# A change to a kernel

A Trainium2 kernel in raw Bass. Each change is traced through the code before it is run; then its result is given, and at the end why.

## The inputs

From the reference program:

~~~python
kernel_name = 'mk_flamingo_gated_d2_seqx_r8_6e9c35'
~~~

The reference program's inputs, by name, type and shape:

~~~text
x: float32 [8, 128, 512]
ctx_4096: float32 [8, 128, 512]
mask_BxSxS2_bk0: bool [8, 128, 128]
g_xattn: float32 [2]
g_ffn: float32 [2]
L0_ffn_A_w: float32 [512, 512]
L0_ffn_B_w: float32 [512, 512]
L0_ffn_Wq_w: float32 [16, 512]
L0_ffn_keys: float32 [64, 16]
L1_xattn_position_bias: float32 [32, 128, 128]
L1_xattn_ln_weight: float32 [512]
L1_xattn_w_q: float32 [4096, 512]
L1_xattn_w_k: float32 [4096, 512]
L1_xattn_w_v: float32 [4096, 512]
L1_xattn_w_out: float32 [512, 4096]
L1_ffn_w1: int32 [5504, 64]
L1_ffn_s1: float32 [11008]
L1_ffn_w2: int32 [5504, 64]
L1_ffn_s2: float32 [11008]
L1_ffn_w3: int32 [5504, 64]
L1_ffn_s3: float32 [11008]
~~~

## The kernel

This version passes the check below. Parts that the changes do not touch are left out, as marked.

~~~python
from contextlib import ExitStack
import concourse.bass as bass
import concourse.mybir as mybir
F32 = mybir.dt.float32
F32R = mybir.dt.float32r
I32 = mybir.dt.int32
U8 = mybir.dt.uint8
ALU = mybir.AluOpType
ACT = mybir.ActivationFunctionType
AX = mybir.AxisListType
P = 128
B = 8
D = 512
DC = D // P
T = B * P
HALF = T // 2
HB = B // 2
NE, RANK, TOPK, RD = 64, 8, 16, 16
LORA_SCALE = 32 / TOPK
HEADS, DH = 32, 128
PAIRS = HEADS // 2
HID = 1376
HC = (HID + P - 1) // P
CHUNK = 2 * DC * P + D
SHIFTS = 10
EPS = 1e-5
FAR = 1e30
LOWEST = -3.0e38
TAKEN = -1.0e38
QK0, QK1, WV, WO = range(4)
BLK = 1024
(LN1_T, SIM, CONTEXT, LN2_T, ROUTE, EXPERTS, GATED_T, MIX, LN3_T) = range(9)
ORDER = [(LN1_T, 0), (LN1_T, 1), (SIM, 0), (SIM, 1), (CONTEXT, 0), (CONTEXT, 1), (LN2_T, 0), (ROUTE, 0),
         (LN2_T, 1), (ROUTE, 1), (EXPERTS, 0), (EXPERTS, 1), (GATED_T, 0), (GATED_T, 1), (MIX, 0),
         (MIX, 1), (LN3_T, 0), (LN3_T, 1)]
def gated_layers(nc, x, ctx, ctxT, mask, small, norm_w, wq_r, keysT, ab, weights, bias, words, scales, out):
    with ExitStack() as stack:
        def sb(name, shape, dt=F32):
            return stack.enter_context(nc.sbuf_tensor(name, shape, dt))
        def sem(name):
            return stack.enter_context(nc.semaphore(name))
        psum = stack.enter_context(nc.psum_tensor("psum", [P, 8, 512], F32))
        PS = [psum[:, i, :] for i in range(8)]
        X = sb("X", [P, B, D])
        XN = sb("XN", [P, B, D])
        xT_hi = sb("xT_hi", [P, DC, T], F32R)
        xT_lo = sb("xT_lo", [P, DC, T], F32R)
        cT_hi = sb("cT_hi", [P, DC, T], F32R)
        cT_lo = sb("cT_lo", [P, DC, T], F32R)
        RAW1 = sb("RAW1", [P, 4096])
        RAW2 = sb("RAW2", [P, 4096])
        R = sb("R", [P, 19456], F32R)
        ident = sb("ident", [P, P])
        par = sb("par", [P, 4])
        gate = sb("gate", [P, 4])
# ... lines 56 to 69 left out
        u_nmx = sb("u_nmx", [P, HB])
        u_sum = sb("u_sum", [P, HB])
        u_rs = sb("u_rs", [P, HB])
        def cut(t, at, *dims):
            n = 1
            for d in dims:
                n *= d
            v = t[:, at:at + n]
            if len(dims) == 2:
                v = v.rearrange("p (a b) -> p a b", a=dims[0])
            if len(dims) == 3:
                v = v.rearrange("p (a b c) -> p a b c", a=dims[0], b=dims[1])
            return v
# ... lines 83 to 88 left out
        def ab_part(half):
            def part(c):
                at = (8192, 12288)[c // 2] + 2048 * half + 1024 * (c % 2)
                return R[:, at:at + 1024]
            return part
        v_hi, v_lo = cut(R, 0, B, 256), cut(R, 2048, B, 256)
        at_hi, at_lo = cut(R, 4096, 2, T), cut(R, 6144, 2, T)
        w_hi = [R[:, 8192:9216], R[:, 12288:13312], R[:, 10240:11264], R[:, 14336:15360]]
        w_lo = [R[:, 9216:10240], R[:, 13312:14336], R[:, 11264:12288], R[:, 15360:16384]]
        q_hi, q_lo = R[:, 16384:16896], R[:, 16896:17408]
        kk = cut(R, 17408, HB, 2 * P)
        k_hi, k_lo = kk[:, :, 0:P], kk[:, :, P:2 * P]
        pT_hi, pT_lo = cut(R, 18432, HB, P), cut(R, 18944, HB, P)
        sc = psum[:, 3:5, :].rearrange("p k (a w) -> p (k a) w", a=2)
        def half(h):
            return range(HB * h, HB * h + HB)
        def out_bank(n):
            return 3 if n == B - 1 else 5 + (4 + n) % 3
        def hid_bank(t, m):
            return (2 * t + m + 1) % 4
# ... lines 109 to 113 left out
        S2 = cut(RAW2, 2048, HB, P)
        E = cut(RAW2, 2560, HB, P)
# ... lines 116 to 142 left out
        w_ready = [sem(f"w_ready{i}") for i in range(4)]
        qk_done, qk_hi_s, qk_lo_s = sem("qk_done"), sem("qk_hi"), sem("qk_lo")
        sc_done, bm_ready, bm_free = sem("sc_done"), sem("bm_ready"), sem("bm_free")
        bm_summed = sem("bm_summed")
        max_s, nmx_s, exp_s, rs_s, p_s = (sem(n) for n in ("max_s", "nmx_s", "exp_s", "rs_s", "p_s"))
        pt_done, pt_hi_s, pt_lo_s = sem("pt_done"), sem("pt_hi"), sem("pt_lo")
        pv_done, at_hi_s, at_lo_s = sem("pv_done"), sem("at_hi"), sem("at_lo")
        fill_done, v_hi_s, fill_free = sem("fill_done"), sem("v_hi"), sem("fill_free")
# ... lines 151 to 156 left out
        def grp(stage, b):
            return 1 + HB * ORDER.index((stage, b // HB)) + b % HB
# ... lines 159 to 190 left out
            def load_chunk(j):
                sp.dma_start(fw, words[j]).then_inc(ld_f, 16)
                sp.dma_start(fs, scales[j]).then_inc(ld_f, 16)
# ... lines 194 to 205 left out
        def _(pool):
# ... lines 207 to 211 left out
            def const_lows(first, hi, lo, raw):
                for c in range(DC):
                    pool.wait_ge(const_hi, first + c + 1)
                    pool.tensor_tensor(lo(c), raw(c), hi(c).bitcast(F32), ALU.subtract).then_inc(const_lo, 1)
            def inverse_root(n):
                for h in range(2):
                    o = slice(HB * h, HB * h + HB)
                    pool.wait_ge(stats_ready, 2 * n - 1 + h)
                    pool.tensor_tensor(rstd[:, o], vareps[:, o], mhalf[:, o], ALU.pow).then_inc(rstd_ready, 1)
# ... lines 221 to 226 left out
            def weight_lo(k, n):
                pool.wait_ge(w_hi_s[k], n + 1)
                pool.tensor_tensor(w_lo[k], RAW1[:, k * BLK:(k + 1) * BLK], w_hi[k].bitcast(F32),
                                   ALU.subtract).then_inc(w_ready[k], 1)
            weight_lo(WV, 0)
            weight_lo(QK0, 0)
# ... lines 233 to 240 left out
            def pair(i, more):
                pool.wait_ge(ld_bias, i * 16 + 16)
                for u in range(4):
                    h, t = u // 2, u % 2
                    pool.wait_ge(bm_free, i * 4 + (u + 1))
                    pool.tensor_tensor(bm[u % 2], madd[:, HB * t:HB * t + HB, :],
                                       bias_t[:, h:h + 1, :].broadcast_to([P, HB, P]),
                                       ALU.add).then_inc(bm_ready, 1)
                    if u < 2:
                        weight_lo((QK1, WO)[u], i)
                    elif more:
                        weight_lo((WV, QK0)[u - 2], i + 1)
# ... lines 253 to 255 left out
            def lows(n):
                pool.wait_ge(f13_hi, n + 1)
                pool.tensor_tensor(f_lo[:, 0:2 * DC * P], fd[:, 0:2 * DC * P],
                                   f_hi[:, 0:2 * DC * P].bitcast(F32), ALU.subtract).then_inc(f13_ready, 1)
                pool.wait_ge(f2_hi, n + 1)
                pool.tensor_tensor(f_lo[:, 2 * DC * P:CHUNK], fd[:, 2 * DC * P:CHUNK],
                                   f_hi[:, 2 * DC * P:CHUNK].bitcast(F32), ALU.subtract).then_inc(f2_ready, 1)
# ... lines 263 to 267 left out
        def _(act):
            def copy(o, i, **k):
                return act.activation(o, i, ACT.Copy, **k)
            act.wait_ge(ld_small, 48)
            act.activation(gate[:], par[:], ACT.Tanh).then_inc(gates_ready, 1)
            def normalise(n, h):
                act.wait_ge(nmr_ready, 2 * n - 1 + h)
                for b in range(HB * h, HB * h + HB):
                    act.activation(XN[:, b, :], X[:, b, :], ACT.Identity, bias=nmr[:, b:b + 1],
                                   scale=rstd[:, b:b + 1]).then_inc(xn_ready, 1)
            def hi_T(g, b, dst):
                act.wait_ge(filled, g + 1)
                copy(dst[:, :, b * P:(b + 1) * P], PS[g % 8].rearrange("p (c t) -> p c t", c=DC)
                     ).then_inc(hi0, 1)
# ... lines 282 to 310 left out
            for b in range(B):
                act.wait_ge(gate_max, b + 1)
                act.activation(eg[:, b, :], sc0[:, b, :], ACT.Exp, bias=negmax[:, b:b + 1]).then_inc(gate_exp, 1)
            for b in range(B):
                hi_T(grp(GATED_T, b), b, zT_hi)
            def weight_hi(k, n):
                act.wait_ge(ld_w[k], n * 16 + 16)
                copy(w_hi[k], RAW1[:, k * BLK:(k + 1) * BLK]).then_inc(w_hi_s[k], 1)
            weight_hi(WV, 0)
            weight_hi(QK0, 0)
# ... lines 321 to 324 left out
            def pair(i, more):
                def qk(u):
                    act.wait_ge(qk_done, i * 8 + (2 * u + 1))
                    copy(q_hi, PS[0]).then_inc(qk_hi_s, 1)
                    act.wait_ge(qk_done, i * 8 + (2 * u + 2))
                    copy(k_hi, PS[1].rearrange("p (a b) -> p a b", a=HB)).then_inc(qk_hi_s, 1)
                def value(n):
                    act.wait_ge(fill_done, i * 12 + (n + 1))
                    copy(v_hi[:, 2 * n:2 * n + 2, :], PS[5 + n % 3].rearrange("p (a b) -> p a b", a=2)
                         ).then_inc(v_hi_s, 1)
                def exps(u):
                    act.wait_ge(nmx_s, i * 4 + (u + 1))
                    for b in range(HB):
                        last = act.activation(E[:, b, :], S2[:, b, :], ACT.Exp, bias=u_nmx[:, b:b + 1],
                                              accum_out=u_sum[:, b:b + 1])
                    last.then_inc(exp_s, 1)
                def pT(u):
                    act.wait_ge(pt_done, i * 4 + (u + 1))
                    copy(pT_hi, PS[2].rearrange("p (a b) -> p a b", a=HB)).then_inc(pt_hi_s, 1)
                def attended(u):
                    act.wait_ge(pv_done, i * 4 + (u + 1))
                    copy(at_hi[:, u // 2, HALF * (u % 2):HALF * (u % 2) + HALF], PS[2]).then_inc(at_hi_s, 1)
                qk(0)
                value(0)
                value(1)
                exps(0)
                weight_hi(QK1, i)
                qk(1)
                pT(0)
                value(2)
                exps(1)
                attended(0)
                weight_hi(WO, i)
                qk(2)
                pT(1)
                value(3)
                exps(2)
                attended(1)
                if more:
                    weight_hi(WV, i + 1)
                qk(3)
                pT(2)
                attended(2)
                exps(3)
                if more:
                    weight_hi(QK0, i + 1)
                pT(3)
                attended(3)
            with act.Fori(0, PAIRS - 1) as i:
                pair(i, True)
            pair(PAIRS - 1, False)
            def split_13(n):
                act.wait_ge(deq_s, n * 7 + 7)
                copy(f_hi[:, 0:2 * DC * P], fd[:, 0:2 * DC * P]).then_inc(f13_hi, 1)
            def split_2(n):
                copy(f_hi[:, 2 * DC * P:CHUNK], fd[:, 2 * DC * P:CHUNK]).then_inc(f2_hi, 1)
            for h in range(2):
                normalise(4, h)
# ... lines 383 to 387 left out
            act.preload_act_table(ACT.Silu)
            def chunk(j, more):
                for t in range(2):
                    act.wait_ge(ab_done, j * 4 + (2 * t + 1))
                    act.activation(hbuf[t], PS[hid_bank(t, 0)], ACT.Silu).then_inc(silu_s, 1)
                    act.wait_ge(h_s, j * 2 + (t + 1))
                    copy(h_hi[:, HALF * t:HALF * t + HALF], hbuf[t]).then_inc(h_hi_s, 1)
                if more:
                    act.wait_ge(ab_done, j * 4 + 4)
                    split_13(j + 1)
                    act.wait_ge(o_done, j * 8 + 8)
                    split_2(j + 1)
# ... lines 400 to 403 left out
        def _(dve):
            own = [0]
            def step(ins):
                own[0] += 1
                return ins.then_inc(v0, 1)
            def settle():
                dve.wait_ge(v0, own[0])
            def sub(o, a, b):
                return dve.tensor_tensor(o, a, b.bitcast(F32), ALU.subtract)
            his = [0]
            def lo_T(g, b, hi, lo):
                his[0] += 1
                dve.wait_ge(hi0, his[0])
                sub(lo[:, :, b * P:(b + 1) * P], PS[g % 8].rearrange("p (c t) -> p c t", c=DC),
                    hi[:, :, b * P:(b + 1) * P]).then_inc(drained, 1)
            def norm_stats(h):
                o = slice(HB * h, HB * h + HB)
                for b in half(h):
                    step(dve.bn_stats(stat[:, b, :], X[:, b, :]))
                settle()
                for b in half(h):
                    step(dve.bn_aggr(mv[:, b, :], stat[:, b, :]))
                settle()
                dve.tensor_scalar(vareps[:, o], mv[:, o, 1], EPS, None, ALU.add).then_inc(stats_ready, 1)
            def norm_shift(n, h):
                o = slice(HB * h, HB * h + HB)
                dve.wait_ge(rstd_ready, 2 * n - 1 + h)
                dve.scalar_tensor_tensor(nmr[:, o], mv[:, o, 0], -1.0, rstd[:, o], ALU.mult, ALU.mult
                                         ).then_inc(nmr_ready, 1)
# ... lines 433 to 460 left out
            def add_in(g, b, k):
                dve.wait_ge(filled, g + 1)
                dve.scalar_tensor_tensor(X[:, b, :], PS[g % 8], gate[:, k:k + 1], X[:, b, :],
                                         ALU.mult, ALU.add).then_inc(drained, 1)
            def add_half_and_norm(stage, h, k, n):
                for b in half(h):
                    add_in(grp(stage, b), b, k)
                    if h == 1 and b == HB + 1:
                        norm_shift(n, 0)
                dve.wait_ge(drained, grp(stage, HB * h + HB - 1) + 1)
                norm_stats(h)
# ... lines 472 to 517 left out
            def rms_input(h):
                o = slice(HB * h, HB * h + HB)
                settle()
                step(dve.tensor_tensor(vareps[:, o], mv[:, o, 1], rstd[:, o], ALU.mult))
                settle()
                step(dve.tensor_tensor(vareps[:, o], vareps[:, o], rstd[:, o], ALU.mult))
                settle()
                dve.tensor_scalar(vareps[:, o], vareps[:, o], EPS, None, ALU.add).then_inc(rms_in, 1)
            def attention_input(h):
                for b in half(h):
                    dve.wait_ge(xn_ready, 2 * B + b + 1)
                    step(dve.scalar_tensor_tensor(X[:, b, :], XN[:, b, :], gate[:, 1:2], X[:, b, :],
                                                  ALU.mult, ALU.add))
                settle()
                dve.wait_ge(rms_ready, 1 + h)
                for b in half(h):
                    dve.scalar_tensor_tensor(XN[:, b, :], XN[:, b, :], rms[:, b:b + 1], nw, ALU.mult, ALU.mult
                                             ).then_inc(y_ready, 1)
# ... lines 536 to 555 left out
            settle()
            def dequantise(n):
                dve.wait_ge(ld_f, n * 32 + 32)
                W13 = slice(0, 2 * DC * P)
                w2 = fw[:, 2 * DC * P:CHUNK].rearrange("p (m r) -> p r m", r=4)
                for k in range(5):
                    part = fw[:, W13] if k == 0 else w2[:, k - 1, :]
                    s = CHUNK + 2 * k
                    dve.tensor_scalar(part, part, fw[:, s:s + 1], fw[:, s + 1:s + 2],
                                      ALU.logical_shift_left, ALU.arith_shift_right).then_inc(deq_s, 1)
                dve.wait_ge(deq_s, n * 7 + 5)
                dve.tensor_tensor(fd[:, W13], fw[:, W13], fs[:, W13], ALU.mult).then_inc(deq_s, 1)
                dve.tensor_tensor(fd[:, 2 * DC * P:CHUNK], fw[:, 2 * DC * P:CHUNK], fs[:, 2 * DC * P:CHUNK],
                                  ALU.mult).then_inc(deq_s, 1)
            def pair(i, more):
                def qk(u):
                    dve.wait_ge(qk_hi_s, i * 8 + (2 * u + 1))
                    sub(q_lo, PS[0], q_hi).then_inc(qk_lo_s, 1)
                    dve.wait_ge(qk_hi_s, i * 8 + (2 * u + 2))
                    sub(k_lo, PS[1].rearrange("p (a b) -> p a b", a=HB), k_hi).then_inc(qk_lo_s, 1)
                def value(n):
                    dve.wait_ge(v_hi_s, i * 4 + (n + 1))
                    sub(v_lo[:, 2 * n:2 * n + 2, :], PS[5 + n % 3].rearrange("p (a b) -> p a b", a=2),
                        v_hi[:, 2 * n:2 * n + 2, :]).then_inc(fill_free, 1)
                def maxima(u):
                    dve.wait_ge(sc_done, i * 4 + (u + 1))
                    dve.wait_ge(bm_ready, i * 4 + (u + 1))
                    dve.tensor_tensor(bm[u % 2], sc[:, :, P:2 * P], bm[u % 2], ALU.add).then_inc(bm_summed, 1)
                    dve.wait_ge(mask_ready, 1)
                    dve.wait_ge(bm_summed, i * 4 + (u + 1))
                    for b in range(HB):
                        dve.tensor_tensor_reduce(S2[:, b, :], sc[:, b, 0:P], bm[u % 2][:, b, :],
                                                 1.0, LOWEST, ALU.add, ALU.max, u_max[:, b:b + 1]
                                                 ).then_inc(max_s, 1)
                    dve.wait_ge(max_s, i * 16 + (4 * u + 4))
                    dve.tensor_scalar(u_nmx[:], u_max[:], -1.0, None, ALU.mult).then_inc(nmx_s, 1)
                    dve.sem_inc(bm_free, 1)
                def normed(u):
                    t = u % 2
                    dve.wait_ge(exp_s, i * 4 + (u + 1))
                    dve.reciprocal(u_rs[:], u_sum[:]).then_inc(rs_s, 1)
                    dve.wait_ge(rs_s, i * 8 + (2 * u + 1))
                    dve.tensor_tensor(u_rs[:], u_rs[:], keep[:, HB * t:HB * t + HB], ALU.mult).then_inc(rs_s, 1)
                    dve.wait_ge(rs_s, i * 8 + (2 * u + 2))
                    dve.tensor_tensor(E, E, u_rs[:].rearrange("p (a o) -> p a o", o=1).broadcast_to([P, HB, P]),
                                      ALU.mult).then_inc(p_s, 1)
                def pT(u):
                    dve.wait_ge(pt_hi_s, i * 4 + (u + 1))
                    sub(pT_lo, PS[2].rearrange("p (a b) -> p a b", a=HB), pT_hi).then_inc(pt_lo_s, 1)
                def attended(u):
                    at = slice(HALF * (u % 2), HALF * (u % 2) + HALF)
                    dve.wait_ge(at_hi_s, i * 4 + (u + 1))
                    sub(at_lo[:, u // 2, at], PS[2], at_hi[:, u // 2, at]).then_inc(at_lo_s, 1)
                def add_out(n):
                    dve.wait_ge(fill_done, i * 12 + (4 + n + 1))
                    dve.scalar_tensor_tensor(X[:, n, :], PS[out_bank(n)], gate[:, 1:2], X[:, n, :],
                                             ALU.mult, ALU.add).then_inc(fill_free, 1)
                qk(0)
                value(0)
                value(1)
                maxima(0)
                normed(0)
                qk(1)
                pT(0)
                value(2)
                maxima(1)
                attended(0)
                normed(1)
                qk(2)
                pT(1)
                value(3)
                maxima(2)
                attended(1)
                normed(2)
                qk(3)
                pT(2)
                attended(2)
                maxima(3)
                add_out(0)
                normed(3)
                if not more:
                    dequantise(0)
                for n in range(1, 4):
                    add_out(n)
                pT(3)
                attended(3)
                if not more:
                    dve.wait_ge(fill_free, 3 + i * 12 + 8)
                    norm_stats(0)
                for n in range(4, 8):
                    add_out(n)
                    if not more and n == 5:
                        norm_shift(4, 0)
            with dve.Fori(0, PAIRS - 1) as i:
                pair(i, True)
            pair(PAIRS - 1, False)
            dve.wait_ge(fill_free, 3 + 12 * PAIRS)
            norm_stats(1)
            for b in half(0):
# ... lines 655 to 658 left out
            def hidden(j, t):
                dve.wait_ge(silu_s, j * 2 + (t + 1))
                dve.wait_ge(ab_done, j * 4 + (2 * t + 2))
                dve.tensor_tensor(hbuf[t], PS[hid_bank(t, 1)], hbuf[t], ALU.mult).then_inc(h_s, 1)
            def hidden_lo(j, t):
                dve.wait_ge(h_hi_s, j * 2 + (t + 1))
                at = slice(HALF * t, HALF * t + HALF)
                sub(h_lo[:, at], hbuf[t], h_hi[:, at]).then_inc(h_lo_s, 1)
            def chunk(j, more):
                if more:
# ... lines 669 to 683 left out
        def _(pe):
            def split_mm(o, wh, wl, mh, ml, first, last):
                pe.matmul(o, wh, mh, start=first, stop=False)
                pe.matmul(o, wh, ml, start=False, stop=False)
                return pe.matmul(o, wl, mh, start=False, stop=last)
            def claim(g):
                if g >= 8:
                    pe.wait_ge(drained, g - 7)
                return PS[g % 8]
            def transpose_tile(g, b):
                ps = claim(g)
                for c in range(DC):
                    last = pe.transpose(ps[:, c * P:(c + 1) * P], XN[:, b, c * P:(c + 1) * P], ident[:])
                last.then_inc(filled, 1)
# ... lines 698 to 703 left out
            def product(g, ps, b, src_hi, src_lo, m_hi, m_lo):
                t = slice(b * P, (b + 1) * P)
                for c in range(DC):
                    last = split_mm(ps, src_hi[:, c, t], src_lo[:, c, t], m_hi(c), m_lo(c), c == 0, c == DC - 1)
                last.then_inc(filled, 1)
# ... lines 709 to 749 left out
            with pe.Fori(0, PAIRS) as i:
                def project(u, s):
                    hi, lo = (xT_hi, xT_lo) if s == 0 else (cT_hi, cT_lo)
                    t = slice(HALF * (u % 2), HALF * (u % 2) + HALF)
                    for c in range(DC):
                        w = slice((s * DC + c) * P, (s * DC + c + 1) * P)
                        last = split_mm(PS[s], w_hi[u // 2][:, w], w_lo[u // 2][:, w], hi[:, c, t], lo[:, c, t],
                                        c == 0, c == DC - 1)
                    last.then_inc(qk_done, 1)
                def values(n):
                    pe.wait_ge(fill_free, i * 12 + (n + 1))
                    for a in range(2):
                        t = slice((2 * n + a) * P, (2 * n + a + 1) * P)
                        for c in range(DC):
                            w = slice(c * 256, (c + 1) * 256)
                            last = split_mm(PS[5 + n % 3][:, a * 256:(a + 1) * 256], cT_hi[:, c, t], cT_lo[:, c, t],
                                            w_hi[WV][:, w], w_lo[WV][:, w], c == 0, c == DC - 1)
                    last.then_inc(fill_done, 1)
                def scores(u):
                    if u == 0:
                        pe.wait_ge(fill_free, i * 12 + 3)
                    pe.wait_ge(qk_lo_s, i * 8 + (2 * u + 2))
                    for b in range(HB):
                        t = slice(b * P, (b + 1) * P)
                        pe.matmul(sc[:, b, :], q_hi[:, t], kk[:, b, :], start=True, stop=False)
                        last = pe.matmul(sc[:, b, :], q_lo[:, t], kk[:, b, :], start=False, stop=True)
                    last.then_inc(sc_done, 1)
                def transpose_p(u):
                    pe.wait_ge(p_s, i * 4 + (u + 1))
                    if u > 0:
                        pe.wait_ge(at_lo_s, i * 4 + u)
                    for b in range(HB):
                        last = pe.transpose(PS[2][:, b * P:(b + 1) * P], E[:, b, :], ident[:])
                    last.then_inc(pt_done, 1)
                def attend(u):
                    pe.wait_ge(pt_lo_s, i * 4 + (u + 1))
                    if u < 2:
                        pe.wait_ge(fill_free, i * 12 + (3 + 2 * u + 2))
                    h = u // 2
                    for b in range(HB):
                        n = HB * (u % 2) + b
                        v = slice(h * DH, (h + 1) * DH)
                        last = split_mm(PS[2][:, b * P:(b + 1) * P], v_hi[:, n, v], v_lo[:, n, v],
                                        pT_hi[:, b, :], pT_lo[:, b, :], True, True)
                    last.then_inc(pv_done, 1)
                def project_out(n, h):
                    ps = PS[out_bank(n)]
                    if h == 0 and n < B - 1:
                        pe.wait_ge(fill_free, i * 12 + (4 + n + 1))
                    elif h == 0:
                        pe.wait_ge(max_s, i * 16 + 16)
                    t = slice(n * P, (n + 1) * P)
                    w = slice(h * D, (h + 1) * D)
                    last = split_mm(ps[:], at_hi[:, h, t], at_lo[:, h, t], w_hi[WO][:, w], w_lo[WO][:, w],
                                    h == 0, h == 1)
                    if h == 1:
                        last.then_inc(fill_done, 1)
                pe.wait_ge(w_ready[QK0], i + 1)
                project(0, 0)
                project(0, 1)
                pe.wait_ge(w_ready[WV], i + 1)
                values(0)
                values(1)
                scores(0)
                project(1, 0)
                project(1, 1)
                transpose_p(0)
                values(2)
                scores(1)
                attend(0)
                pe.wait_ge(w_ready[QK1], i + 1)
                project(2, 0)
                project(2, 1)
                transpose_p(1)
                values(3)
                scores(2)
                attend(1)
                project(3, 0)
                project(3, 1)
                transpose_p(2)
                pe.wait_ge(w_ready[WO], i + 1)
                project_out(0, 0)
                project_out(1, 0)
                attend(2)
                scores(3)
                project_out(2, 0)
                pe.wait_ge(at_lo_s, i * 4 + 3)
                for n in range(3):
                    project_out(n, 1)
                project_out(3, 0)
                project_out(3, 1)
                transpose_p(3)
                project_out(4, 0)
                project_out(5, 0)
                attend(3)
                project_out(6, 0)
                project_out(7, 0)
                pe.wait_ge(at_lo_s, i * 4 + 4)
                for n in range(4, 8):
                    project_out(n, 1)
            pe.wait_ge(fill_free, 3 + 12 * PAIRS)
            for b in half(0):
                pe.wait_ge(xn_ready, 3 * B + b + 1)
# ... lines 853 to 855 left out
            def hidden(j, t):
                at = slice(HALF * t, HALF * t + HALF)
                for m in range(2):
                    for c in range(DC):
                        w = slice((m * DC + c) * P, (m * DC + c + 1) * P)
                        last = split_mm(PS[hid_bank(t, m)], f_hi[:, w], f_lo[:, w], xT_hi[:, c, at],
                                        xT_lo[:, c, at], c == 0, c == DC - 1)
                    last.then_inc(ab_done, 1)
            def out(j):
                pe.wait_ge(f2_ready, j + 1)
                for n in range(B):
                    if n % HB == 0:
                        pe.wait_ge(h_lo_s, j * 2 + (n // HB + 1))
                    pe.wait_ge(o_free, j * 8 + (n + 1))
                    t = slice(n * P, (n + 1) * P)
                    w = slice(2 * DC * P, CHUNK)
                    split_mm(PS[4 + n % 4], h_hi[:, t], h_lo[:, t], f_hi[:, w], f_lo[:, w], True, True
                             ).then_inc(o_done, 1)
# ... lines 874 to 897 left out
        qk = np.stack([q[:, :, :, h], k[:, :, :, h]])
# ... lines 899 to 902 left out
    bias = a["L1_xattn_position_bias"].reshape(PAIRS, 2, P, P).transpose(0, 2, 1, 3)
    def spread(packed, s, rows, cols):
        n = np.arange(rows * cols).reshape(rows, cols)
        return packed[n // 128, n % 64].T, s[n // 64].T
    words = np.zeros((HC, P, CHUNK + SHIFTS), np.int32)
    scales = np.zeros((HC, P, CHUNK), np.float32)
    def hidden_chunks(m):
        m = np.pad(m, ((0, 0), (0, HC * P - HID)))
        return m.reshape(DC, P, HC, P).transpose(2, 1, 0, 3).reshape(HC, P, DC * P)
    for at, n in ((0, "1"), (DC * P, "3")):
# ... lines 913 to 931 left out
def kernel(**inputs):
    import numpy as np
    from concourse import bacc
    from concourse.bass_utils import run_bass_kernel_spmd
    arrays = _layouts(np, {k: np.asarray(v) for k, v in inputs.items()})
    nc = bacc.Bacc("TRN2", target_bir_lowering=False, num_devices=1)
    aps = {k: nc.dram_tensor(f"in_{k}", v.shape, mybir.dt.from_np(v.dtype), kind="ExternalInput").ap()
           for k, v in arrays.items()}
    out = nc.dram_tensor("out_x", (B, P, D), F32, kind="ExternalOutput").ap()
    gated_layers(nc, out=out, **aps)
    result = run_bass_kernel_spmd(nc, [{f"in_{k}": v for k, v in arrays.items()}], core_ids=[0])
    return result.results[0]["out_x"]
~~~

## The check

Each version is built for the chip and then run in the instruction-level simulator with its race detector on. The run must end, and the outputs must be finite and agree with the reference within bounds. A version can fail by a data race, a semaphore race, a deadlock, NaN or inf, wrong values, a read of memory that it has not written, or a refusal by the build. The simulator fills memory that was never written with NaN and refuses most reads of bytes that still belong to an earlier tile.

## Change 1, to the kernel above

~~~diff
--- before.py
+++ after.py
@@ -98,12 +98,19 @@
         q_hi, q_lo = R[:, 16384:16896], R[:, 16896:17408]
         kk = cut(R, 17408, HB, 2 * P)
         k_hi, k_lo = kk[:, :, 0:P], kk[:, :, P:2 * P]
-        pT_hi, pT_lo = cut(R, 18432, HB, P), cut(R, 18944, HB, P)
+        pp = cut(R, 18432, HB, 2 * P)
+        pT_hi, pT_lo = pp[:, :, 0:P], pp[:, :, P:2 * P]
         sc = psum[:, 3:5, :].rearrange("p k (a w) -> p (k a) w", a=2)
+        def unit(u):
+            return u % 2, u // 2
+        V_FILLS = {0: (0, 1), 2: (6, 7)}
+        O_FILLS = {1: range(2, 6), 3: range(8, 12)}
+        def fills(i, k, first):
+            return k + 1 if first and k < 2 else i * 12 + (k - 3)
+        def fill_bank(k, first):
+            return 5 + (k if first and k < 2 else k - 4) % 3
         def half(h):
             return range(HB * h, HB * h + HB)
-        def out_bank(n):
-            return 3 if n == B - 1 else 5 + (4 + n) % 3
         def hid_bank(t, m):
             return (2 * t + m + 1) % 4
         f_hi, f_lo = R[:, 8192:8192 + CHUNK], R[:, 8192 + CHUNK:8192 + 2 * CHUNK]
@@ -146,7 +153,8 @@
         bm_summed = sem("bm_summed")
         max_s, nmx_s, exp_s, rs_s, p_s = (sem(n) for n in ("max_s", "nmx_s", "exp_s", "rs_s", "p_s"))
         pt_done, pt_hi_s, pt_lo_s = sem("pt_done"), sem("pt_hi"), sem("pt_lo")
-        pv_done, at_hi_s, at_lo_s = sem("pv_done"), sem("at_hi"), sem("at_lo")
+        pv_done, pv_summed = sem("pv_done"), sem("pv_summed")
+        at_hi_s, at_lo_s = sem("at_hi"), sem("at_lo")
         fill_done, v_hi_s, fill_free = sem("fill_done"), sem("v_hi"), sem("fill_free")
         ld_f, deq_s, f13_hi, f13_ready, f2_hi, f2_ready = (
             sem(n) for n in ("ld_f", "deq_s", "f13_hi", "f13_ready", "f2_hi", "f2_ready"))
@@ -241,15 +249,17 @@
             def pair(i, more):
                 pool.wait_ge(ld_bias, i * 16 + 16)
                 for u in range(4):
-                    h, t = u // 2, u % 2
+                    h, t = unit(u)
                     pool.wait_ge(bm_free, i * 4 + (u + 1))
                     pool.tensor_tensor(bm[u % 2], madd[:, HB * t:HB * t + HB, :],
                                        bias_t[:, h:h + 1, :].broadcast_to([P, HB, P]),
                                        ALU.add).then_inc(bm_ready, 1)
-                    if u < 2:
-                        weight_lo((QK1, WO)[u], i)
-                    elif more:
-                        weight_lo((WV, QK0)[u - 2], i + 1)
+                    if u == 0:
+                        weight_lo(QK1, i)
+                weight_lo(WO, i)
+                if more:
+                    weight_lo(QK0, i + 1)
+                    weight_lo(WV, i + 1)
             with pool.Fori(0, PAIRS - 1) as i:
                 pair(i, True)
             pair(PAIRS - 1, False)
@@ -322,57 +332,55 @@
                 normalise(3, h)
             for b in range(B):
                 hi_T(grp(LN3_T, b), b, xT_hi)
-            def pair(i, more):
-                def qk(u):
+            def half_unit(i, u):
+                def pT():
+                    act.wait_ge(pt_done, i * 4 + u)
+                    copy(pT_hi, PS[2].rearrange("p (a b) -> p a b", a=HB)).then_inc(pt_hi_s, 1)
+                def attended():
+                    h, t = unit((u - 1) % 4)
+                    act.wait_ge(pv_summed, i * 4 + u)
+                    copy(at_hi[:, h, HALF * t:HALF * t + HALF].rearrange("p (a b) -> p a b", a=HB), E
+                         ).then_inc(at_hi_s, 1)
+                return pT, attended
+            def pair(i, first=False, last=False):
+                def value(k):
+                    act.wait_ge(fill_done, fills(i, k, first))
+                    n = k if k < 2 else k - 4
+                    copy(v_hi[:, 2 * n:2 * n + 2, :], PS[fill_bank(k, first)].rearrange("p (a b) -> p a b", a=2)
+                         ).then_inc(v_hi_s, 1)
+                for u in range(4):
+                    pT, attended = half_unit(i, u)
                     act.wait_ge(qk_done, i * 8 + (2 * u + 1))
                     copy(q_hi, PS[0]).then_inc(qk_hi_s, 1)
+                    if u > 0 or not first:
+                        pT()
+                    if u == 0:
+                        weight_hi(QK1, i)
+                    elif u == 2:
+                        weight_hi(WO, i)
+                    elif u == 3 and not last:
+                        weight_hi(QK0, i + 1)
                     act.wait_ge(qk_done, i * 8 + (2 * u + 2))
                     copy(k_hi, PS[1].rearrange("p (a b) -> p a b", a=HB)).then_inc(qk_hi_s, 1)
-                def value(n):
-                    act.wait_ge(fill_done, i * 12 + (n + 1))
-                    copy(v_hi[:, 2 * n:2 * n + 2, :], PS[5 + n % 3].rearrange("p (a b) -> p a b", a=2)
-                         ).then_inc(v_hi_s, 1)
-                def exps(u):
+                    if u > 0 or not first:
+                        attended()
+                    if u in V_FILLS:
+                        value(V_FILLS[u][0])
                     act.wait_ge(nmx_s, i * 4 + (u + 1))
                     for b in range(HB):
-                        last = act.activation(E[:, b, :], S2[:, b, :], ACT.Exp, bias=u_nmx[:, b:b + 1],
-                                              accum_out=u_sum[:, b:b + 1])
-                    last.then_inc(exp_s, 1)
-                def pT(u):
-                    act.wait_ge(pt_done, i * 4 + (u + 1))
-                    copy(pT_hi, PS[2].rearrange("p (a b) -> p a b", a=HB)).then_inc(pt_hi_s, 1)
-                def attended(u):
-                    act.wait_ge(pv_done, i * 4 + (u + 1))
-                    copy(at_hi[:, u // 2, HALF * (u % 2):HALF * (u % 2) + HALF], PS[2]).then_inc(at_hi_s, 1)
-                qk(0)
-                value(0)
-                value(1)
-                exps(0)
-                weight_hi(QK1, i)
-                qk(1)
-                pT(0)
-                value(2)
-                exps(1)
-                attended(0)
-                weight_hi(WO, i)
-                qk(2)
-                pT(1)
-                value(3)
-                exps(2)
-                attended(1)
-                if more:
-                    weight_hi(WV, i + 1)
-                qk(3)
-                pT(2)
-                attended(2)
-                exps(3)
-                if more:
-                    weight_hi(QK0, i + 1)
-                pT(3)
-                attended(3)
-            with act.Fori(0, PAIRS - 1) as i:
-                pair(i, True)
-            pair(PAIRS - 1, False)
+                        exped = act.activation(E[:, b, :], S2[:, b, :], ACT.Exp, bias=u_nmx[:, b:b + 1],
+                                               accum_out=u_sum[:, b:b + 1])
+                    exped.then_inc(exp_s, 1)
+                    if u == 3 and not last:
+                        weight_hi(WV, i + 1)
+                    if u in V_FILLS:
+                        value(V_FILLS[u][1])
+            pair(0, first=True)
+            with act.Fori(1, PAIRS - 1) as i:
+                pair(i)
+            pair(PAIRS - 1, last=True)
+            for step_hi in half_unit(PAIRS, 0):
+                step_hi()
             def split_13(n):
                 act.wait_ge(deq_s, n * 7 + 7)
                 copy(f_hi[:, 0:2 * DC * P], fd[:, 0:2 * DC * P]).then_inc(f13_hi, 1)
@@ -567,15 +575,29 @@
                 dve.tensor_tensor(fd[:, W13], fw[:, W13], fs[:, W13], ALU.mult).then_inc(deq_s, 1)
                 dve.tensor_tensor(fd[:, 2 * DC * P:CHUNK], fw[:, 2 * DC * P:CHUNK], fs[:, 2 * DC * P:CHUNK],
                                   ALU.mult).then_inc(deq_s, 1)
-            def pair(i, more):
-                def qk(u):
-                    dve.wait_ge(qk_hi_s, i * 8 + (2 * u + 1))
-                    sub(q_lo, PS[0], q_hi).then_inc(qk_lo_s, 1)
-                    dve.wait_ge(qk_hi_s, i * 8 + (2 * u + 2))
-                    sub(k_lo, PS[1].rearrange("p (a b) -> p a b", a=HB), k_hi).then_inc(qk_lo_s, 1)
-                def value(n):
+            def half_unit(i, u):
+                def pT():
+                    dve.wait_ge(pt_hi_s, i * 4 + u)
+                    sub(pT_lo, PS[2].rearrange("p (a b) -> p a b", a=HB), pT_hi).then_inc(pt_lo_s, 1)
+                def attended():
+                    h, t = unit((u - 1) % 4)
+                    at = slice(HALF * t, HALF * t + HALF)
+                    dve.wait_ge(pv_done, i * 4 + u)
+                    dve.tensor_reduce(E, sc.rearrange("p b (s q) -> p b q s", s=2), AX.X, ALU.add).then_inc(pv_summed, 1)
+                    dve.wait_ge(at_hi_s, i * 4 + u)
+                    sub(at_lo[:, h, at].rearrange("p (a b) -> p a b", a=HB), E,
+                        at_hi[:, h, at].rearrange("p (a b) -> p a b", a=HB)).then_inc(at_lo_s, 1)
+                return pT, attended
+            def add_out(i, k, first=False):
+                n = k + 2 if k < 6 else k - 8
+                dve.wait_ge(fill_done, fills(i, k, first))
+                dve.scalar_tensor_tensor(X[:, n, :], PS[fill_bank(k, first)], gate[:, 1:2], X[:, n, :],
+                                         ALU.mult, ALU.add).then_inc(fill_free, 1)
+            def pair(i, first=False, last=False):
+                def value(k):
+                    n = k if k < 2 else k - 4
                     dve.wait_ge(v_hi_s, i * 4 + (n + 1))
-                    sub(v_lo[:, 2 * n:2 * n + 2, :], PS[5 + n % 3].rearrange("p (a b) -> p a b", a=2),
+                    sub(v_lo[:, 2 * n:2 * n + 2, :], PS[fill_bank(k, first)].rearrange("p (a b) -> p a b", a=2),
                         v_hi[:, 2 * n:2 * n + 2, :]).then_inc(fill_free, 1)
                 def maxima(u):
                     dve.wait_ge(sc_done, i * 4 + (u + 1))
@@ -591,7 +613,7 @@
                     dve.tensor_scalar(u_nmx[:], u_max[:], -1.0, None, ALU.mult).then_inc(nmx_s, 1)
                     dve.sem_inc(bm_free, 1)
                 def normed(u):
-                    t = u % 2
+                    t = unit(u)[1]
                     dve.wait_ge(exp_s, i * 4 + (u + 1))
                     dve.reciprocal(u_rs[:], u_sum[:]).then_inc(rs_s, 1)
                     dve.wait_ge(rs_s, i * 8 + (2 * u + 1))
@@ -599,56 +621,42 @@
                     dve.wait_ge(rs_s, i * 8 + (2 * u + 2))
                     dve.tensor_tensor(E, E, u_rs[:].rearrange("p (a o) -> p a o", o=1).broadcast_to([P, HB, P]),
                                       ALU.mult).then_inc(p_s, 1)
-                def pT(u):
-                    dve.wait_ge(pt_hi_s, i * 4 + (u + 1))
-                    sub(pT_lo, PS[2].rearrange("p (a b) -> p a b", a=HB), pT_hi).then_inc(pt_lo_s, 1)
-                def attended(u):
-                    at = slice(HALF * (u % 2), HALF * (u % 2) + HALF)
-                    dve.wait_ge(at_hi_s, i * 4 + (u + 1))
-                    sub(at_lo[:, u // 2, at], PS[2], at_hi[:, u // 2, at]).then_inc(at_lo_s, 1)
-                def add_out(n):
-                    dve.wait_ge(fill_done, i * 12 + (4 + n + 1))
-                    dve.scalar_tensor_tensor(X[:, n, :], PS[out_bank(n)], gate[:, 1:2], X[:, n, :],
-                                             ALU.mult, ALU.add).then_inc(fill_free, 1)
-                qk(0)
-                value(0)
-                value(1)
-                maxima(0)
-                normed(0)
-                qk(1)
-                pT(0)
-                value(2)
-                maxima(1)
-                attended(0)
-                normed(1)
-                qk(2)
-                pT(1)
-                value(3)
-                maxima(2)
-                attended(1)
-                normed(2)
-                qk(3)
-                pT(2)
-                attended(2)
-                maxima(3)
-                add_out(0)
-                normed(3)
-                if not more:
-                    dequantise(0)
-                for n in range(1, 4):
-                    add_out(n)
-                pT(3)
-                attended(3)
-                if not more:
-                    dve.wait_ge(fill_free, 3 + i * 12 + 8)
-                    norm_stats(0)
-                for n in range(4, 8):
-                    add_out(n)
-                    if not more and n == 5:
-                        norm_shift(4, 0)
-            with dve.Fori(0, PAIRS - 1) as i:
-                pair(i, True)
-            pair(PAIRS - 1, False)
+                for u in range(4):
+                    pT, attended = half_unit(i, u)
+                    dve.wait_ge(qk_hi_s, i * 8 + (2 * u + 1))
+                    sub(q_lo, PS[0], q_hi).then_inc(qk_lo_s, 1)
+                    if u > 0 or not first:
+                        pT()
+                    dve.wait_ge(qk_hi_s, i * 8 + (2 * u + 2))
+                    sub(k_lo, PS[1].rearrange("p (a b) -> p a b", a=HB), k_hi).then_inc(qk_lo_s, 1)
+                    if u > 0 or not first:
+                        attended()
+                    outs = [] if first and u == 1 else list(O_FILLS.get(u, []))
+                    for k in outs[0:1]:
+                        add_out(i, k, first)
+                    maxima(u)
+                    for k in outs[1:2]:
+                        add_out(i, k, first)
+                    if u in V_FILLS:
+                        value(V_FILLS[u][0])
+                    normed(u)
+                    for k in outs[2:4]:
+                        add_out(i, k, first)
+                    if u in V_FILLS:
+                        value(V_FILLS[u][1])
+            pair(0, first=True)
+            with dve.Fori(1, PAIRS - 1) as i:
+                pair(i)
+            pair(PAIRS - 1, last=True)
+            last_pT, last_attended = half_unit(PAIRS, 0)
+            last_pT()
+            dve.wait_ge(fill_free, 3 + 12 * PAIRS - 4)
+            norm_stats(0)
+            last_attended()
+            norm_shift(4, 0)
+            dequantise(0)
+            for k in O_FILLS[1]:
+                add_out(PAIRS, k)
             dve.wait_ge(fill_free, 3 + 12 * PAIRS)
             norm_stats(1)
             for b in half(0):
@@ -747,106 +755,98 @@
                         transpose_tile(g, b)
             pe.wait_ge(drained, LAST0 + 1)
             pe.sem_inc(fill_free, 3)
-            with pe.Fori(0, PAIRS) as i:
+            def transpose_p(i, u):
+                pe.wait_ge(p_s, i * 4 + u)
+                for b in range(HB):
+                    last = pe.transpose(PS[2][:, b * P:(b + 1) * P], E[:, b, :], ident[:])
+                last.then_inc(pt_done, 1)
+            def attend(i, u, first=False):
+                h, t = unit((u - 1) % 4)
+                v = slice(h * DH, (h + 1) * DH)
+                pe.wait_ge(pt_lo_s, i * 4 + u)
+                if h == 0:
+                    pe.wait_ge(fill_free, 3 + fills(i, V_FILLS[2 * t][1], first))
+                for b in range(HB):
+                    n = HB * t + b
+                    pe.matmul(sc[:, b, :], v_hi[:, n, v], pp[:, b, :], start=True, stop=False)
+                    last = pe.matmul(sc[:, b, :], v_lo[:, n, v], pp[:, b, :], start=False, stop=True)
+                last.then_inc(pv_done, 1)
+            def output_tile(i, k, first=False):
+                n = k + 2 if k < 6 else k - 8
+                pe.wait_ge(fill_free, fills(i, k, first))
+                t = slice(n * P, (n + 1) * P)
+                for h in range(2):
+                    w = slice(h * D, (h + 1) * D)
+                    last = split_mm(PS[fill_bank(k, first)], at_hi[:, h, t], at_lo[:, h, t], w_hi[WO][:, w],
+                                    w_lo[WO][:, w], h == 0, h == 1)
+                last.then_inc(fill_done, 1)
+            def pair(i, first=False):
                 def project(u, s):
+                    h, half_ = unit(u)
                     hi, lo = (xT_hi, xT_lo) if s == 0 else (cT_hi, cT_lo)
-                    t = slice(HALF * (u % 2), HALF * (u % 2) + HALF)
+                    t = slice(HALF * half_, HALF * half_ + HALF)
                     for c in range(DC):
                         w = slice((s * DC + c) * P, (s * DC + c + 1) * P)
-                        last = split_mm(PS[s], w_hi[u // 2][:, w], w_lo[u // 2][:, w], hi[:, c, t], lo[:, c, t],
+                        last = split_mm(PS[s], w_hi[h][:, w], w_lo[h][:, w], hi[:, c, t], lo[:, c, t],
                                         c == 0, c == DC - 1)
                     last.then_inc(qk_done, 1)
-                def values(n):
-                    pe.wait_ge(fill_free, i * 12 + (n + 1))
-                    for a in range(2):
-                        t = slice((2 * n + a) * P, (2 * n + a + 1) * P)
-                        for c in range(DC):
-                            w = slice(c * 256, (c + 1) * 256)
-                            last = split_mm(PS[5 + n % 3][:, a * 256:(a + 1) * 256], cT_hi[:, c, t], cT_lo[:, c, t],
-                                            w_hi[WV][:, w], w_lo[WV][:, w], c == 0, c == DC - 1)
-                    last.then_inc(fill_done, 1)
+                def value(k, a):
+                    n = 2 * (k if k < 2 else k - 4) + a
+                    if a == 0:
+                        pe.wait_ge(fill_free, fills(i, k, first))
+                    t = slice(n * P, (n + 1) * P)
+                    for c in range(DC):
+                        w = slice(c * 256, (c + 1) * 256)
+                        last = split_mm(PS[fill_bank(k, first)][:, a * 256:(a + 1) * 256], cT_hi[:, c, t],
+                                        cT_lo[:, c, t], w_hi[WV][:, w], w_lo[WV][:, w], c == 0, c == DC - 1)
+                    if a == 1:
+                        last.then_inc(fill_done, 1)
                 def scores(u):
-                    if u == 0:
-                        pe.wait_ge(fill_free, i * 12 + 3)
                     pe.wait_ge(qk_lo_s, i * 8 + (2 * u + 2))
+                    if u > 0 or not first:
+                        pe.wait_ge(pv_summed, i * 4 + u)
                     for b in range(HB):
                         t = slice(b * P, (b + 1) * P)
                         pe.matmul(sc[:, b, :], q_hi[:, t], kk[:, b, :], start=True, stop=False)
                         last = pe.matmul(sc[:, b, :], q_lo[:, t], kk[:, b, :], start=False, stop=True)
                     last.then_inc(sc_done, 1)
-                def transpose_p(u):
-                    pe.wait_ge(p_s, i * 4 + (u + 1))
-                    if u > 0:
-                        pe.wait_ge(at_lo_s, i * 4 + u)
-                    for b in range(HB):
-                        last = pe.transpose(PS[2][:, b * P:(b + 1) * P], E[:, b, :], ident[:])
-                    last.then_inc(pt_done, 1)
-                def attend(u):
-                    pe.wait_ge(pt_lo_s, i * 4 + (u + 1))
+                for u in range(4):
                     if u < 2:
-                        pe.wait_ge(fill_free, i * 12 + (3 + 2 * u + 2))
-                    h = u // 2
-                    for b in range(HB):
-                        n = HB * (u % 2) + b
-                        v = slice(h * DH, (h + 1) * DH)
-                        last = split_mm(PS[2][:, b * P:(b + 1) * P], v_hi[:, n, v], v_lo[:, n, v],
-                                        pT_hi[:, b, :], pT_lo[:, b, :], True, True)
-                    last.then_inc(pv_done, 1)
-                def project_out(n, h):
-                    ps = PS[out_bank(n)]
-                    if h == 0 and n < B - 1:
-                        pe.wait_ge(fill_free, i * 12 + (4 + n + 1))
-                    elif h == 0:
-                        pe.wait_ge(max_s, i * 16 + 16)
-                    t = slice(n * P, (n + 1) * P)
-                    w = slice(h * D, (h + 1) * D)
-                    last = split_mm(ps[:], at_hi[:, h, t], at_lo[:, h, t], w_hi[WO][:, w], w_lo[WO][:, w],
-                                    h == 0, h == 1)
-                    if h == 1:
-                        last.then_inc(fill_done, 1)
-                pe.wait_ge(w_ready[QK0], i + 1)
-                project(0, 0)
-                project(0, 1)
-                pe.wait_ge(w_ready[WV], i + 1)
-                values(0)
-                values(1)
-                scores(0)
-                project(1, 0)
-                project(1, 1)
-                transpose_p(0)
-                values(2)
-                scores(1)
-                attend(0)
-                pe.wait_ge(w_ready[QK1], i + 1)
-                project(2, 0)
-                project(2, 1)
-                transpose_p(1)
-                values(3)
-                scores(2)
-                attend(1)
-                project(3, 0)
-                project(3, 1)
-                transpose_p(2)
-                pe.wait_ge(w_ready[WO], i + 1)
-                project_out(0, 0)
-                project_out(1, 0)
-                attend(2)
-                scores(3)
-                project_out(2, 0)
-                pe.wait_ge(at_lo_s, i * 4 + 3)
-                for n in range(3):
-                    project_out(n, 1)
-                project_out(3, 0)
-                project_out(3, 1)
-                transpose_p(3)
-                project_out(4, 0)
-                project_out(5, 0)
-                attend(3)
-                project_out(6, 0)
-                project_out(7, 0)
-                pe.wait_ge(at_lo_s, i * 4 + 4)
-                for n in range(4, 8):
-                    project_out(n, 1)
+                        pe.wait_ge(w_ready[u], i + 1)
+                    project(u, 0)
+                    if u > 0 or not first:
+                        transpose_p(i, u)
+                    project(u, 1)
+                    if u > 0 or not first:
+                        attend(i, u, first)
+                    outs = [] if first and u == 1 else list(O_FILLS.get(u, []))
+                    if u == 0:
+                        pe.wait_ge(w_ready[WV], i + 1)
+                    if u == 3:
+                        pe.wait_ge(w_ready[WO], i + 1)
+                        pe.wait_ge(at_lo_s, i * 4 + 2)
+                    elif outs:
+                        pe.wait_ge(at_lo_s, i * 4)
+                    for k in outs[0:1]:
+                        output_tile(i, k, first)
+                    for k in V_FILLS.get(u, [])[0:1]:
+                        value(k, 0)
+                    scores(u)
+                    for k in outs[1:4]:
+                        output_tile(i, k, first)
+                    for k in V_FILLS.get(u, [])[0:1]:
+                        value(k, 1)
+                    for k in V_FILLS.get(u, [])[1:2]:
+                        value(k, 0)
+                        value(k, 1)
+            pair(0, first=True)
+            with pe.Fori(1, PAIRS) as i:
+                pair(i)
+            transpose_p(PAIRS, 0)
+            attend(PAIRS, 0)
+            pe.wait_ge(at_lo_s, 4 * PAIRS)
+            for k in O_FILLS[1]:
+                output_tile(PAIRS, k)
             pe.wait_ge(fill_free, 3 + 12 * PAIRS)
             for b in half(0):
                 pe.wait_ge(xn_ready, 3 * B + b + 1)
~~~

### Trace

1. The diff hunk by hunk.
   - Layout: pT_hi and pT_lo become interleaved halves of `pp` (R 18432..19455). `unit`, `V_FILLS`, `O_FILLS`, `fills`, `fill_bank` are added and `out_bank` goes.
   - Semaphores: `pv_summed` is added.
   - Pool: `unit(u)`; weight_lo order becomes QK1, WO, QK0, WV.
   - ACT: one loop over u with transpose and attend work of the previous unit; pair 0 peeled, last pair peeled, tail `half_unit(PAIRS, 0)`.
   - DVE: the same skew; attended sums two halves of `sc` into E; add_out by k; a tail with norm_stats, dequantise and four add_outs.
   - PE: attend writes `sc` (banks 3, 4) instead of PS[2]; output tiles use banks 5..7; pair 0 peeled; a tail of transpose, attend and four output tiles.

2. Layout. `pp` has 4 x 256 = 1024 elements, the same bytes as before. `attend` streams `pp[:, b, :]`, 256 columns, into `sc[:, b, :]`, one quarter of two banks. Each group is closed by `stop=True` before the next `start=True`, so clearing the bank's written bits does not cut an open group; the Trainium skill (PSUM page) says the clear leaves data in place. The four products v_hi·p_hi, v_lo·p_hi, v_hi·p_lo, v_lo·p_lo are summed by the reduce over s. The value is right.

3. Does anything collide on `sc`? Attend at step u overwrites the scores of unit u-1. PE has passed `pe.wait_ge(p_s, i * 4 + u)`, and DVE's normed follows its maxima. The next scores wait `pv_summed >= i*4+u`, incremented by the reduce itself. ACT does not read these banks in the pairs. Ordered both ways.

4. E now carries attention sums. The transposes read E; pt_done, pt_hi_s, pt_lo_s and pv_done chain them before the reduce writes E. ACT copies after `pv_summed`; the DVE subtraction waits `at_hi_s`. ACT's next exps wait `nmx_s`, whose instruction stands behind that subtraction and behind DVE's wait on max_s. No overlap found.

5. Units: u = 0..3 gives (h,t) = (0,0), (1,0), (0,1), (1,1).
   - QK0 serves u=0 and 2, QK1 serves 1 and 3; `pe.wait_ge(w_ready[u], i + 1)` covers both first uses.
   - QK0 for i+1 is rewritten after qk_done i*8+7, past project(2).
   - WO is rewritten at u=2 after qk_done i*8+5, past the previous pair's tiles at u=1.
   - WV is rewritten after exps(3), which needs scores(3), past value(7).
   - Pool's WO lows follow bm(3), needing maxima(1) only, and PE wants WO at u=3. No cycle.

6. V and attended buffers. value(0), value(1) rewrite batches 0..3 at u=0; their readers ran at u=1, 2 of the previous pair. value(6), value(7) rewrite batches 4..7 at u=2, after the attend at u=0. Tiles k=8..11 (n=0..3) wait at_lo i*4+2, units 0 and 1; tiles k=2..5 (n=4..7) wait at_lo i*4 of the next pair, units 2 and 3 of the one before. These match.

7. Fill numbering, pair 0 (`first`).
   - k=0, 1 give 1, 2; u=1 outs are empty; k=6, 7 give 3, 4; k=8..11 give 5..8. Eight fills.
   - Banks: 5, 6, 7, 5, 6, 7, 5, 6.
   - PE's `fill_free >= f` with the initial 3 means f-3 frees, the right reuse distance for three banks.

8. Fill numbering, pair 1: k=0, 1 give 9, 10 in banks 7, 5; k=2..5 give 11..14 in banks 6, 7, 5, 6; k=6, 7 give 15, 16; k=8..11 give 17..20. Twelve fills, continuous with pair 0. Can PE stall here? k=11 (20) needs 17 frees; the 17th is add_out(8), which DVE does before maxima(3), so it does not depend on a later fill. Middle pair i=8: 93..104, following 92. Last pair i=15: k=0 gives 177, k=11 gives 188. The sequence closes at every pair boundary.

9. Does the tail continue it? After pair 15 the fills done are 188, and with all of them freed fill_free is 191. DVE's own line agrees: `dve.wait_ge(fill_free, 3 + 12 * PAIRS - 4)` is 191. The tail has no k=0 and k=1 values, so its four tiles are fills 189..192. But `fills(PAIRS, k)` with first False is `i * 12 + (k - 3)`: k=2 gives 191, then 192, 193, 194. Two fills are numbered that never happen.

10. Tail on PE.
    - transpose_p(16, 0) waits p_s >= 64, reached by normed(3) of pair 15. attend(16, 0) has h=1, no fill wait. at_lo_s >= 64 is reached by last_attended.
    - output_tile(16, 2): `pe.wait_ge(fill_free, fills(i, k, first))` is 191; met. Its last matmul brings fill_done from 188 to 189.
    - output_tile(16, 3) waits fill_free >= 192; the value is 191 until DVE frees tile 189.

11. Tail on DVE. last_pT, then the wait for 191, norm_stats(0), last_attended, norm_shift, dequantise, then add_out(16, 2): `dve.wait_ge(fill_done, fills(i, k, first))` is fill_done >= 191. The value is 189. Its free is the only thing that lifts fill_free to 192, and PE's next tile is the only thing that lifts fill_done to 190. PE waits for DVE and DVE for PE.

12. Can anything else move these counters? fill_done is incremented in `value` and `output_tile` on PE only; fill_free by the single `pe.sem_inc(fill_free, 3)` and by DVE's value and add_out. The left-out lines are unchanged, and the old code's first value waited for fill_done 1 and its total for 3 + 12·16 = 195, so they add nothing before the end of the pairs. The later `wait_ge(fill_free, 3 + 12 * PAIRS)` also needs 192 frees, while 188 are reached. No bank or order of schedule helps; the wait is a plain count.

13. Remaining places. The tensor_reduce reads PSUM as one tensor input and writes fp32 to SBUF, allowed for VectorE. dequantise moves behind last_attended; where fw and fd lie is left out. SP's loading order for the weights is left out as well. f_hi and f_lo cover R 8192..11263, not WO at 14336..16383, so the tail tiles' weights are not overwritten by the split.

14. Weighing. The buffer orderings traced close by named semaphores, and no operand looked illegal. The count in the tail fails on every schedule: DVE needs fill 191 when at most 189 exist, PE needs a free that DVE cannot give. The forecast is a deadlock after the last pair, before the MLP part starts producing.

Verdict before the run: it deadlocks (chance of passing: 3 in 100).

### Result

The version deadlocked.

~~~text
DeadlockException: Deadlock detected!
simulate(): machine quiescent with 67 timeline(s) still parked — deadlock:
  core 0 I-1687: parked on SemWait { wait: SyncWait { sync_type: semaphore, id: 162, ant_name: Some("fill_done"), wait_mode: sem_ge_imm, wait_value: Some(191), wait_reg: None }, receive_overhead_ns: 7 }
  core 0 I-270: parked on SemWait { wait: SyncWait { sync_type: semaphore, id: 116, ant_name: Some("stats_ready"), wait_mode: sem_ge_imm, wait_value: Some(8), wait_reg: None }, receive_overhead_ns: 35 }
[cut]
~~~

## Trying a fix

Steps 9 to 11 found this: the message's `fill_done` wait for 191 is `add_out(PAIRS, 2)`, while the tail's first tile is fill 189. Its bank also needs correction: k=2 gives bank 6, still fill 188's; the rotation requires 7.

~~~diff
--- before.py
+++ after.py
@@ -656,6 +656,6 @@
             norm_shift(4, 0)
             dequantise(0)
-            for k in O_FILLS[1]:
-                add_out(PAIRS, k)
+            for k in range(12, 16):
+                add_out(PAIRS - 1, k)
             dve.wait_ge(fill_free, 3 + 12 * PAIRS)
             norm_stats(1)
@@ -846,6 +846,6 @@
             attend(PAIRS, 0)
             pe.wait_ge(at_lo_s, 4 * PAIRS)
-            for k in O_FILLS[1]:
-                output_tile(PAIRS, k)
+            for k in range(12, 16):
+                output_tile(PAIRS - 1, k)
             pe.wait_ge(fill_free, 3 + 12 * PAIRS)
             for b in half(0):
~~~

With pair 15, k=12..15 gives fills 189..192, banks 7, 5, 6, 7 and, through `k - 8`, batches 4..7 on both engines. Waits of `fill_free` then ask for the free three fills earlier in the same bank, and the total reaches 195. The message shows DVE already past `dequantise(0)`. A race that the deadlock hid, or a conflict in the left-out MLP start, remains the risk; the printed buffers leave that small. Chance of passing: 88 in 100.

The patched version passed the check.

The pass confirms that the drain completes with fills 189 to 192 in banks 7, 5, 6, 7; the patched version was not run on a chip. The patch cures the fault and gives up no part of the skew. No run tested the numbers and banks apart. "still fill 188's" was wrong, and so was the claim that the bank needs correction. PE's tail tiles stand behind `pe.wait_ge(at_lo_s, 4 * PAIRS)`, whose last increment DVE makes in `last_attended`, after its own wait for `fill_free` of 191, so all 188 earlier fills are freed by then, with the old tile wait or the mended one. With the numbers mended alone, the tiles would use banks 6, 7, 5, 6, and the wait of fill 192 for 189 frees would cover the one reuse, of bank 6. The rotation 7, 5, 6, 7 keeps the numbering uniform; the numbers are what cure the deadlock.

## Why change 1 failed

A wait for a count can be met only by increments that do not themselves wait for it; that is plain counting in the code. Before the change nothing drained after the loop: every pair made its own 12 fills, so `i * 12 + (4 + n + 1)` named fills that existed.

On a chip (not run) the wait is equally unsatisfiable, and the Trainium skill's page on debugging hangs lists unsatisfiable waits as a cause of hangs.

The trace in hindsight. The forecast was right, by the real cause. Steps 9 to 11 decided it, and they hold. Step 5's "needing maxima(1) only" rests on the starting count of `bm_free`, in left-out lines; step 12 leans partly on left-out lines too. Reaching the tail supports the orderings of steps 3 to 8 for this run, and so does the patched version, which leaves pairs 0 to 15 and their numbering as they were. The trace named no second fault. It counted the tail's waits but did not work out its banks, which the first try added.

To carry over. When a skewed loop is given a peeled first trip and a drain after the last, count the increments actually made before and inside the drain, and compare them with the value its shared numbering formula yields there. A formula that presumes skipped slots in the drain waits for increments that never come.
